# A change to a kernel

A Trainium2 kernel in raw Bass. Each change is traced through the code before it is run; then its result is given, and at the end why.

## The inputs

From the reference program:

~~~python
kernel_name = 'mk_audio_tower_d1_tok_audfeat1024_r4_892d62'
~~~

The reference program's inputs, by name, type and shape:

~~~text
x: float32 [128, 256, 8]
L0_tok_conv_w: float32 [8, 64, 16]
L0_tok_emb_w: float32 [256, 512]
L0_tok_emb_b: float32 [256]
L0_attn_Wq: float32 [256, 256]
L0_attn_bq: float32 [256]
L0_attn_Wl: float32 [256, 64]
L0_attn_bl: float32 [64]
L0_attn_Wk: float32 [64, 256]
L0_attn_bk: float32 [256]
L0_attn_Wv: float32 [64, 256]
L0_attn_bv: float32 [256]
L0_attn_Wo: float32 [256, 256]
L0_attn_bo: float32 [256]
L0_ffn_router_weight: float32 [16, 256]
L0_ffn_e_bias: float32 [16]
L0_ffn_gate_w: float32 [16, 128, 256]
L0_ffn_up_w: float32 [16, 128, 256]
L0_ffn_down_w: float32 [16, 256, 128]
L0_ffn_sh_gate_w: float32 [256, 256]
L0_ffn_sh_up_w: float32 [256, 256]
L0_ffn_sh_down_w: float32 [256, 256]
~~~

## The kernel

This version passes the check below. Parts that the changes do not touch are left out, as marked.

~~~python
from contextlib import ExitStack
import concourse.bass as bass
from concourse import mybir
F32 = mybir.dt.float32
F32R = mybir.dt.float32r
BF16 = mybir.dt.bfloat16
I32 = mybir.dt.int32
U32 = mybir.dt.uint32
ALU = mybir.AluOpType
ACT = mybir.ActivationFunctionType
AX_X = mybir.AxisListType.X
P = 128
TOK = 2048
SEQ = 16
D = 256
KD = D // P
CH = 512
NCH = TOK // CH
NT = CH // P
HC = 256
NHC = TOK // HC
HT = HC // P
NTT = TOK // P
STREAMS = 4
Q = 32
NQ = P // Q
NB = 2 * NQ * HT * 2
NE = 16
NSH = 2
NU = NE + NSH
NGRP, TOPG, TOPK = 4, 2, 4
# ... lines 32 to 35 left out
BIG = 3.4028234e38
R = TOK + P
# ... lines 38 to 65 stand in the diff
    for word in order.split():
        name, c = word.split(".")
        yield name, int(c)
def tower(nc, x_t, tok_w, attn_w, ffn_w, cols, rows, tri, ident, out_t, comb_d):
    at = {"end": (nc.sbuf_base + 63) // 64 * 64}
    def sb(name, shape, dt=F32, over=None, skip=0):
        size = 2 if dt == BF16 else 4
        for n in shape[1:]:
            size *= n
        start = at[over] + skip if over else at["end"]
        at[name] = start
        if not over:
            at["end"] += (size + 31) // 32 * 32
        assert start + size <= nc.sbuf_usable_end, (name, start, size)
        return nc.alloc_sbuf_tensor_at(name, shape, dt, offset=start)
    with ExitStack() as ctx:
        def sem(name):
            return ctx.enter_context(nc.semaphore(name))
        def pair(name):
            return sem(name + "0"), sem(name + "1")
        def psum(name, shape):
            return ctx.enter_context(nc.psum_tensor(name, shape, F32))
        xs = nc.dram_tensor("xs", (NE * R + P, ROW), F32, kind="Internal").ap()
        yr = nc.dram_tensor("yr", (TOK * TOPK, D), F32, kind="Internal").ap()
        ffn = sb("ffn", [P, NU, 3 * D])
        aw = sb("aw", [P, W_END])
        xn2t = sb("xn2t", [P, KD, TOK])
        hres = sb("hres", [P, NTT, D])
        w_tok = sb("w_tok", [P, D])
        ident_s = sb("ident_s", [P, P])
# ... lines 96 to 110 left out
        before = sb("before", [P, P], BF16)
        ones = sb("ones", [P, P], BF16)
        er1 = sb("er1", [P, NE])
        thr = sb("thr", [P, NE])
        upto = sb("upto", [P, NE, NE])
        kcol = sb("kcol", [P, 2])
        tok4 = sb("tok4", [P, NTT])
        rstd = sb("rstd", [P, STREAMS, 2, 6, HT])
        zero = sb("zero", [P, ROW])
        m_bf = sb("m_bf", [P, NTT, NE], BF16)
        m_sum = sb("m_sum", [P, NCH, NE], BF16)
        w_sel = sb("w_sel", [P, NTT, NE])
# ... lines 123 to 131 stand in the diff
            x_s.append(sb(f"x_s{i}", [P, HC]))
            xn.append(sb(f"xn{i}", [P, HT, D]))
# ... lines 134 to 141 left out
        p32 = [nc.alloc_sbuf_tensor_at(f"p32_{i}", [P, NB, Q], F32, offset=at[f"q_s{i}"]) for i in range(STREAMS)]
        emb_s = sb("emb_s", [P, 4 * (D + Q)], over="keo3")
        xn2 = [sb(f"xn2_{i}", [P, HT, ROW]) for i in range(NHC)]
# ... lines 145 to 149 left out
        def two(name, shape, dt=F32):
# ... lines 151 to 158 left out
        sel = two("sel", [P, NT, NE])
        slot = two("slot", [P, NT, NE])
# ... lines 161 to 167 stand in the diff
            size = 4
            for n in shape[1:]:
                size *= n
            at["b"] += (size + 31) // 32 * 32
            return t
        banks = psum("banks", [P, 8, 512])
        ps = [banks[:, 2 * i:2 * i + 2, :] for i in range(STREAMS)]
        sg_s = after("sg_s", [P, 2, CH])
        h_s = after("h_s", [P, 2, NSH, CH])
        xb = after("xb", [P, XB, 2, ROW])
# ... lines 178 to 193 stand in the diff
        ln_bn, ln_mv, ln_neg, ln_var, ln_rs, ln_nmr = (pair(x) for x in ("ln_bn", "ln_mv", "ln_neg", "ln_var", "ln_rs", "ln_nmr"))
        xn_done, xn_tr, xnt_done = (pair(x) for x in ("xn_done", "xn_tr", "xnt_done"))
        lat_mm, lat_done, q_mm, q_done = (sem(x) for x in ("lat_mm", "lat_done", "q_mm", "q_done"))
        kv_mm, k_done, v_done = (sem(x) for x in ("kv_mm", "k_done", "v_done"))
        sc_mm, sc_even, sc_done, sm_max, sm_sub, sm_exp, sm_sum, sm_rc = (
            sem(x) for x in ("sc_mm", "sc_even", "sc_done", "sm_max", "sm_sub", "sm_exp", "sm_sum", "sm_rc"))
        p_done, p_odd, pt_done, pv_half, pv_mm, ot_odd, ot_done = (sem(x) for x in ("p_done", "p_odd", "pt_done", "pv_half", "pv_mm", "ot_odd", "ot_done"))
# ... lines 201 to 212 stand in the diff
        block = ctx.enter_context(nc.Block())
        def bc(ap, n):
            return ap.unsqueeze(len(ap.shape)).to_broadcast([*ap.shape, n])
        def flat(ap):
            return ap.rearrange("p a b -> p (a b)")
        def spread(ap, n):
            return ap.unsqueeze(2).to_broadcast([ap.shape[0], ap.shape[1], n, ap.shape[2]])
        def tile_cols(t):
# ... lines 221 to 228 stand in the diff
            return banks[:, 2 * (c % STREAMS) + b, :]
# ... lines 230 to 240 stand in the diff
            return b.rearrange("p (x h i) -> p x h i", h=2, i=Q)[:, :, h, :]
        def blocks_of(i, b):
            return ot[i][:, :, :].rearrange("p m (t b r i) -> p (m t) b r i", b=2, r=2, i=Q)[:, :, b, :, :]
        def load_tab(engine, r, a, b, top):
            return nc.values_load_multi_w_load_instructions(
                tab[0:1, r, a:b], engines=[engine], min_val=0, max_val=top,
                skip_runtime_bounds_check_because="the table is clamped to this range where it is made")[1]
        @block.sync
        def _(sp):
            def load_x(c):
# ... lines 251 to 256 stand in the diff
            sp.dma_start(row[:, :], rows).then_inc(small_in, 16)
            sp.dma_start(ident_s[:, :], ident).then_inc(small_in, 16)
            sp.dma_start(tri_s[:, :], tri).then_inc(small_in, 16)
# ... lines 260 to 263 left out
            sp.wait_ge(pool_consts, 1)
            sp.dma_start(xs[NE * R:NE * R + P, :], zero[:, :]).then_inc(dummy_in, 16)
            for c in range(STREAMS, NHC):
# ... lines 267 to 299 stand in the diff
                if (s, c) in SCATTERED:
# ... lines 301 to 303 left out
            def step(s, c):
                i, n, b0, b1 = c % STREAMS, c + 1, bank(c, 0), bank(c, 1)
# ... lines 306 to 404 left out
                if s == "gu":
                    shared_gate_up(c // NSH, c % NSH)
# ... lines 407 to 418 stand in the diff
                    last = pe.matmul(out[:, t * NE:(t + 1) * NE], before[:, :], m_bf[:, c * NT + t, :], start=t == 0, stop=False, skip_group_check=True)
# ... lines 420 to 422 left out
                for d in range(c):
# ... lines 424 to 433 stand in the diff
                if n == 0:
                    pe.wait_ge(ffn_in, 16 * NU)
                    pe.wait_ge(lg_exp, NHC - 1)
# ... lines 437 to 492 stand in the diff
                                 start=True, stop=True)
# ... lines 494 to 498 left out
            for s, c in steps(PE_ORDER):
                step(s, c)
                if s == "lat" and c == 0:
# ... lines 502 to 534 stand in the diff
                i, n, b0, b1 = c % STREAMS, c + 1, bank(c, 0), bank(c, 1)
                if s == "relu":
                    act.wait_ge(h0_mm, n)
                    act.activation(hres[:, half_tiles(c), :], token_major(b0), ACT.Relu).then_inc(h0_done, 1)
# ... lines 539 to 582 left out
                if s == "lge":
                    if c // 2 > 1:
                        act.wait_ge(wj_done, c // 2 - 1)
                    act.wait_ge(lg_mm, n)
                    act.activation(flat(score[c // 2 % 2][:, c % 2 * HT:c % 2 * HT + HT, :]), b1[:, 0:HT * NE], ACT.Exp, scale=-1.0).then_inc(lg_exp, 1)
                if s == "si":
# ... lines 589 to 600 stand in the diff
                    act.wait_ge(y_out[p % YB], 32 * (p // YB))
                act.activation(ys[:, p % YB, :, :].rearrange("p j d -> p (j d)"), banks[:, 4 + p % 2, :], ACT.Copy).then_inc(y_done, 1)
            act.wait_ge(wtok_mm, 1)
            act.activation(w_tok[:, :], bank(1, 1)[:, 0:D], ACT.Copy).then_inc(wtok_done, 1)
# ... lines 605 to 635 stand in the diff
                i, n = c % STREAMS, c + 1
# ... lines 637 to 645 left out
            def step(s, c):
                i, n, b0, b1 = c % STREAMS, c + 1, bank(c, 0), bank(c, 1)
# ... lines 648 to 686 left out
                if s == "sl":
                    slots_of(c // 2, b1)
# ... lines 689 to 710 stand in the diff
                dve.tensor_tensor(brow[:, :], bank(STREAMS - 1, 1)[0:2, 0:D], row[0:2, D:2 * D], ALU.add).then_inc(brow_step, 1)
# ... lines 712 to 715 left out
            def groups_of(c):
                i = c % 2
                done = [(GROUP_OPS + EXPERT_OPS) * c]
                def follow(ins):
                    done[0] += 1
                    ins.then_inc(route, 1)
                    dve.wait_ge(route, done[0])
# ... lines 723 to 751 left out
                def follow(ins):
                    done[0] += 1
                    ins.then_inc(route, 1)
                    dve.wait_ge(route, done[0])
# ... lines 756 to 770 left out
                def follow(ins):
                    done[0] += 1
                    ins.then_inc(slot_step, 1)
                    dve.wait_ge(slot_step, done[0])
# ... lines 775 to 791 left out
            def weights_of(c):
                i = c % 2
                done = [WEIGHT_OPS * c]
                def follow(ins):
                    done[0] += 1
                    ins.then_inc(wj_step, 1)
                    dve.wait_ge(wj_step, done[0])
                w = w_sel[:, four(c), :]
                tot = rg[i][:, 2, :, 0]
# ... lines 801 to 807 left out
                follow(dve.tensor_tensor(by_rank, by_rank, spread(w_sel[:, four(c), :], TOPK), ALU.mult))
# ... lines 809 to 837 stand in the diff
                    dve.wait_ge(y_out[p % YB], 32 * (p // YB))
                for j in range(2):
                    last = dve.tensor_copy(yidx[:, p % YB, j:j + 1], xb[:, p % XB, j, :].bitcast(U32)[:, bass.ds(experts[j] + D, 1)])
                last.then_inc(yidx_done, 1)
# ... lines 842 to 872 left out
            for h in range(4):
                last = dve.tensor_scalar(bk_e[:, h, :], col[:, C_BK:C_BK + KD], hmask[:, h:h + 1], None, ALU.mult)
# ... lines 875 to 903 stand in the diff
                i, n = c % STREAMS, c + 1
                r = rstd[:, i, a, :, :]
                pool.wait_ge(ln_mv[a], n)
                pool.tensor_tensor(r[:, 0, :], mv[i][a][:, :, 1], r[:, 3, :], ALU.add).then_inc(ln_var[a], 1)
# ... lines 908 to 912 left out
            def step(s, c):
                if s in ("rs1", "rs2"):
                    norm(int(s == "rs2"), c)
                elif s == "iota":
                    iotas_of()
                else:
                    scatter(c // 2, int(s[1]))
            def scatter(c, t):
                pool.wait_ge(rows_ready, c + 1)
                if (c, t) in CLEAR_OF:
                    scores, values = CLEAR_OF[c, t]
                    pool.wait_ge(sc_mm, scores)
# ... lines 925 to 931 stand in the diff
                                                     ([[P, NE]], 0, 0, 400, NE), ([[0, 1]], 0, 1, 416, 1), ([[0, 1]], 0, P, 417, 1),
# ... lines 933 to 963 left out
    experts = []
# ... lines 965 to 969 left out
    ffn = np.stack([np.concatenate([halves(a.T), halves(b.T), d.T], 1) for a, b, d in experts])
# ... lines 971 to 980 left out
    out = nc.dram_tensor("out_t", (D, TOK), F32, kind="ExternalOutput").ap()
# ... lines 982 to 985 left out
~~~

## The check

Each version is built for the chip and then run in the instruction-level simulator with its race detector on. The run must end, and the outputs must be finite and agree with the reference within bounds. A version can fail by a data race, a semaphore race, a deadlock, NaN or inf, wrong values, a read of memory that it has not written, or a refusal by the build. The simulator fills memory that was never written with NaN and refuses most reads of bytes that still belong to an earlier tile.

## Change 1, to the kernel above

~~~diff
--- before.py
+++ after.py
@@ -38,28 +38,32 @@
 ROW = D + NE
 TILES = 80
 PAIRS = TILES // 2
+FULL = 32
+PAST2, PAST3 = 24, 32
 SKIP = 1 << 20
 C_BQ, C_BL, C_BK, C_BV, C_EVEN, C_ODD, NCOL = 0, 2, 3, 5, 7, 8, 9
 W_Q, W_L, W_K, W_V, W_O, W_R, W_END = 0, 512, 768, 1024, 1280, 1792, 1824
-XB, YB, XT = 6, 4, 3
-TB, OB = 6, 4
-GROUP_OPS, EXPERT_OPS, SLOT_OPS, WEIGHT_OPS, TAB_OPS = 11, 4, 5, 8, 9
+XB, YB, XT = 6, 8, 3
+YL, TB, OB = 8, 4, 3
+GROUP_OPS, EXPERT_OPS, SLOT_OPS, WEIGHT_OPS, TAB_OPS = 11, 4, 5, 8, (18, 16)
 PE_ORDER = """h0.0 h0.1 h0.2 tr1.0 h0.3 lat.0 tr1.1 q.0 lat.1 tr1.2 kv.0 q.1 lat.2 q.2 sc.0 kv.1 tr1.3 kv.2 sc.1 lat.3 sc.2 q.3 pv.0 kv.3 pv.1 wo.0 sc.3
 wo.1 h0.4 pv.2 tr2.0 h0.5 lg.0 tr2.1 wo.2 lg.1 pv.3 h0.6 tr1.4 tr1.5 tr2.2 lat.4 wo.3 lg.2 q.4 rank.1 lat.5 kv.4 tr2.3 tr1.6 h0.7 q.5 lg.3
 sc.4 lat.6 q.6 tr1.7 kv.5 lat.7 kv.6 rank.3 sc.5 pv.4 sc.6 q.7 wo.4 kv.7 pv.5 sc.7 tr2.4 wo.5 lg.4 pv.6 wo.6 tr2.5 pv.7 lg.5 wo.7 tr2.6 lg.6
-gu.0 rank.5 tr2.7 gu.1 lg.7 gu.2 sd.0 gu.3 rank.7 gu.4 gu.5 tab.7 gu.6 sd.1 gu.7 sd.2 sd.3"""
+gu.0 rank.5 tr2.7 gu.1 lg.7 gu.2 sd.0 tab.5 gu.3 rank.7 gu.4 sd.1 gu.5 sd.2"""
 ACT_ORDER = """relu.0 relu.1 xn1.0 relu.2 te1.0 xn1.1 relu.3 late.0 xn1.2 te1.1 qe.0 late.1 xn1.3 te1.2 ve.0 ke.0 late.2 qe.1 qe.2 sel.0 ve.1 ke.1 exp.0
 ke.2 sel.1 te1.3 ve.2 p32.0 late.3 exp.1 sel.2 qe.3 p32.1 ps.0 exp.2 ke.3 ps.1 ve.3 p32.2 sel.3 xn2.0 relu.4 exp.3 ps.2 te2.0 xn2.1 relu.5
 lge.0 p32.3 te2.1 xn1.4 lge.1 xn1.5 ps.3 xn2.2 relu.6 te1.4 te1.5 te2.2 late.4 xn1.6 lge.2 qe.4 xn2.3 late.5 ve.4 ke.4 te2.3 relu.7 qe.5
 lge.3 te1.6 sel.4 late.6 xn1.7 qe.6 te1.7 ve.5 exp.4 late.7 ke.5 p32.4 ve.6 ke.6 sel.5 ps.4 sel.6 exp.5 qe.7 exp.6 ve.7 p32.5 ke.7 p32.6
-ps.5 xn2.4 sel.7 te2.4 exp.7 lge.4 ps.6 p32.7 xn2.5 te2.5 ps.7 xn2.6 lge.5 te2.6 lge.6 xn2.7 si.0 te2.7 si.1 lge.7 si.2 si.3 si.4 si.5 si.6
-si.7"""
+ps.5 xn2.4 sel.7 te2.4 exp.7 lge.4 ps.6 p32.7 xn2.5 te2.5 ps.7 xn2.6 lge.5 te2.6 lge.6 xn2.7 si.0 te2.7 si.1 lge.7 si.2 si.3 si.4 si.5"""
 DVE_ORDER = """ln1.0 ln1.1 ln1.2 ln1.3 iota.0 smx.0 sum.0 brow.0 smx.1 T.0 sum.1 smx.2 T.1 ps2.0 sum.2 ps2.1 dn2.0 T.2 smx.3 dn2.1 sum.3 ps2.2 ln1.4 ln1.5
 T.3 dn2.2 rtA.1 ps2.3 ln1.6 rtB.1 dn2.3 sl.1 wj.1 ln1.7 rtA.3 smx.4 rtB.3 sum.4 sl.3 T.4 wj.3 smx.5 ps2.4 smx.6 sum.5 dn2.4 T.5 sum.6 T.6
-ps2.5 smx.7 dn2.5 sum.7 ps2.6 T.7 dn2.6 ps2.7 rtA.5 dn2.7 rtB.5 sl.5 gm.0 wj.5 gm.1 rtA.7 gm.2 rtB.7 sa.0 sl.7 gm.3 tb.7 gm.4 wj.7 tc.7 gm.5
-gm.6 sa.1 gm.7 sa.2 sa.3"""
+ps2.5 smx.7 dn2.5 sum.7 ps2.6 T.7 dn2.6 ps2.7 rtA.5 dn2.7 rtB.5 sl.5 gm.0 tb.5 gm.1 rtA.7 gm.2 rtB.7 tc.5 sa.0 sl.7 gm.3 wj.5 gm.4 sa.1
+tb.7 gm.5 wj.7 sa.2"""
 POOL_ORDER = """rs1.0 rs1.1 rs1.2 rs1.3 iota.0 rs2.0 rs2.1 rs1.4 rs1.5 rs2.2 rs1.6 rs2.3 s0.1 rs1.7 s1.1 s2.1 s3.1 s0.3 rs2.4 s1.3 rs2.5 s2.3 rs2.6 s3.3
 rs2.7 s0.5 s1.5 s2.5 s3.5 s0.7 s1.7 s2.7 s3.7"""
+TABLE_AT = 3
+SUM_AT = {32 + 2 * c: c for c in range(4)}
+ADD_AT = {29 + n: [(n // 2, 2 * (n % 2)), (n // 2, 2 * (n % 2) + 1)] for n in range(11)}
 CLEAR_OF = {(0, 0): (4, 4), (0, 1): (5, 4), (0, 3): (7, 5), (1, 1): (8, 6), (1, 2): (8, 7), (1, 3): (8, 8)}
 SCATTERED = {('sc', 4): 1, ('sc', 5): 3, ('pv', 5): 5, ('pv', 6): 6, ('pv', 7): 7}
 def steps(order):
@@ -123,9 +127,19 @@
         wj = sb("wj", [P, NTT, TOPK])
         idx = sb("idx", [P, NTT, TOPK], U32)
         cnt = sb("cnt", [P, 3, NE])
-        tab_f = sb("tab_f", [P, 4])
+        tab_f = sb("tab_f", [P, 2, 4])
         tab = sb("tab", [1, 2, TILES], I32)
         zrow = sb("zrow", [1, NE], I32)
+        tiles_e = sb("tiles_e", [P, 3, NE])
+        len_e = sb("len_e", [P, 3, NE])
+        sum_e = sb("sum_e", [P, 3, NE])
+        at_e = sb("at_e", [P, 3, NE])
+        low_e = sb("low_e", [P, 3, NE])
+        used_e = sb("used_e", [P, 2, NE])
+        mem_e = sb("mem_e", [P, 3, NE])
+        past_e = sb("past_e", [P, 3, NE])
+        val_e = sb("val_e", [P, 3, NE])
+        reg_e = sb("reg_e", [P, NE])
         at["phase"] = at["end"]
         x_s, xn, q_s, xnt, keo, v_s, sd, lat, ot, pt = ([] for _ in range(10))
         for i in range(STREAMS):
@@ -161,7 +175,7 @@
         slots = two("slots", [P, NT, 8])
         which = two("which", [P, NT, TOPK, NE])
         jay = two("jay", [P, NT, NE])
-        grid = sb("grid", [P, NE, NE])
+        grid = sb("grid", [P, 3, NE, NE], over="keo3", skip=2304)
         at["b"] = at["phase"]
         def after(name, shape, dt=F32):
             t = sb(name, shape, dt, over="b")
@@ -178,16 +192,17 @@
         xts = after("xts", [P, XT, 2, KD, P])
         g_s = after("g_s", [P, 2, 2, P])
         hb = after("hb", [P, 2, 2, P])
-        hts = after("hts", [P, 2, 2, P])
+        wgu = after("wgu", [P, 2, 2, 2 * D])
         ys = after("ys", [P, YB, 2, D])
         yidx = after("yidx", [P, YB, 2], U32)
-        at["b"] = at["xb"]
-        yl = after("yl", [P, NTT, TOPK, D])
-        acc = after("acc", [P, TB, D])
-        part = after("part", [P, TB, D])
-        out_s = after("out_s", [P, OB, KD, HC])
+        assert at["b"] <= at["grid"]
+        yl = after("yl", [P, YL, TOPK, D])
+        out_s = sb("out_s", [P, OB, KD, HC], over="aw")
+        part = sb("part", [P, NT, D], over="xn2t")
+        acc = sb("acc", [P, TB, D], over="xn2t", skip=4 * TOK)
+        assert NT * D <= 3 * CH and TB * D <= 3 * CH and OB * KD * HC <= W_END
         tok_in, small_in, aw_in, dummy_in, zero_in = (sem(x) for x in ("tok_in", "small_in", "aw_in", "dummy_in", "zero_in"))
-        x_in, scat, ffn_in = [sem(f"x_in{i}") for i in range(STREAMS)], pair("scat"), sem("ffn_in")
+        x_in, scat, ffn_in = [sem(f"x_in{i}") for i in range(STREAMS)], [sem(f"scat{i}") for i in range(NCH)], sem("ffn_in")
         iotas, consts, masks, pool_consts, half_done = (sem(x) for x in ("iotas", "consts", "masks", "pool_consts", "half_done"))
         wtok_mm, wtok_done, brow_mm, brow_step, brow_done = (sem(x) for x in ("wtok_mm", "wtok_done", "brow_mm", "brow_step", "brow_done"))
         h0_mm, h0_done = sem("h0_mm"), sem("h0_done")
@@ -201,12 +216,14 @@
         wo_mm, h1_done, lg_mm, lg_exp = (sem(x) for x in ("wo_mm", "h1_done", "lg_mm", "lg_exp"))
         route, sel_done, rank_mm, slot_step, slot_done, rows_ready, scattered = (
             sem(x) for x in ("route", "sel_done", "rank_mm", "slot_step", "slot_done", "rows_ready", "scattered"))
-        wj_step, wj_done, cnt_mm, tab_step, tab_tr, tab_done = (sem(x) for x in ("wj_step", "wj_done", "cnt_mm", "tab_step", "tab_tr", "tab_done"))
+        wj_step, wj_done, cnt_mm, tab_step, tab_tr, tab_done, zrow_done = (
+            sem(x) for x in ("wj_step", "wj_done", "cnt_mm", "tab_step", "tab_tr", "tab_done", "zrow_done"))
         sh_mm, sh_silu, sh_gated, sh_down, sh_added = (sem(x) for x in ("sh_mm", "sh_silu", "sh_gated", "sh_down", "sh_added"))
         xb_in = [sem(f"xb_in{i}") for i in range(XB)]
         y_out = [sem(f"y_out{i}") for i in range(YB)]
-        tx, xt_done, gu_mm, g_done, h_done, th, ht_done, dn_mm, y_done, yidx_done = (
-            sem(x) for x in ("tx", "xt_done", "gu_mm", "g_done", "h_done", "th", "ht_done", "dn_mm", "y_done", "yidx_done"))
+        tx, xt_done, gu_mm, g_done, h_done, dn_mm, y_done, yidx_done = (
+            sem(x) for x in ("tx", "xt_done", "gu_mm", "g_done", "h_done", "dn_mm", "y_done", "yidx_done"))
+        wgu_done = pair("wgu_done")
         yl_in = [sem(f"yl_in{i}") for i in range(NTT)]
         acc_step, acc_done, part_done, acc_mm, out_done = (sem(x) for x in ("acc_step", "acc_done", "part_done", "acc_mm", "out_done"))
         stored = [sem(f"stored{i}") for i in range(OB)]
@@ -221,8 +238,10 @@
             return slice(t * P, t * P + P)
         def four(c):
             return slice(c * NT, c * NT + NT)
-        def h_bank(p):
-            return banks[:, 3 + p % 2 * 3, 0:2 * P]
+        def x_bank(p):
+            return banks[:, p % 2 * 3, :]
+        def gu_bank(p):
+            return banks[:, 1 + p % 2, :].rearrange("p (j a n) -> p j a n", j=2, a=2)
         def half_tiles(c):
             return slice(c * HT, c * HT + HT)
         def bank(c, b):
@@ -230,11 +249,18 @@
         def token_major(b):
             return b.rearrange("p (t d) -> p t d", d=D)
         def sum_bank(c):
-            return banks[:, (0, 3, 6, 7)[c % OB], :].rearrange("p (k n) -> p k n", k=KD)
-        def columns(expert):
+            return banks[:, 6 + c % 2, :].rearrange("p (k n) -> p k n", k=KD)
+        def gu_columns(expert):
             w = ffn[:, :, :].rearrange("p u n -> p (u n)")
-            gu = w[:, bass.ds((expert + NSH) * 3 * D, 2 * D)].rearrange("p (a k i) -> p k a i", a=2, k=KD)
-            return gu, w[:, bass.ds((expert + NSH) * 3 * D + 2 * D, D)]
+            return w[:, bass.ds((expert + NSH) * 3 * D, 2 * D)]
+        def down_columns(expert):
+            w = ffn[:, :, :].rearrange("p u n -> p (u n)")
+            return w[:, bass.ds((expert + NSH) * 3 * D + 2 * D, D)]
+        def sh_banks(n):
+            first = n % NSH * (4 if n < NSH * (NCH - 1) else 2)
+            return banks[:, first:first + 2, :]
+        def sd_bank(j, b):
+            return banks[:, 2 + 4 * b if j < NCH - 1 else 4 + b, :]
         def of_pair(i, j0, j1):
             return ps[i].rearrange("p b (x j) -> p (b x) j", j=Q)[:, :, j0:j1]
         def of_head(b, h):
@@ -251,6 +277,12 @@
                 if c >= STREAMS:
                     sp.wait_ge(h0_mm, c - STREAMS + 1)
                 sp.dma_start(x_s[c % STREAMS][:, :], x_t[:, c * HC:(c + 1) * HC]).then_inc(x_in[c % STREAMS], 16)
+            def load_results(t, pairs):
+                for s in range(YB):
+                    sp.wait_ge(y_out[s], 32 * (pairs // YB))
+                if t >= YL:
+                    sp.wait_ge(acc_done, t - YL + 1)
+                sp.dma_start(yl[:, t % YL, :, :], yr[t * P * TOPK:(t + 1) * P * TOPK, :].rearrange("(p j) d -> p j d", j=TOPK)).then_inc(yl_in[t], 16)
             sp.dma_start(emb_s[:, :], tok_w).then_inc(tok_in, 16)
             load_x(0)
             sp.dma_start(col[:, :], cols).then_inc(small_in, 16)
@@ -267,33 +299,33 @@
                 load_x(c)
             for u in range(NU):
                 sp.dma_start(ffn[:, u, :], ffn_w[u]).then_inc(ffn_in, 16)
-            sp.wait_ge(tab_done, 2)
-            at_e = nc.values_load_multi_w_load_instructions(
-                zrow[0:1, :], engines=[sp.engine], min_val=0, max_val=NE * R,
-                skip_runtime_bounds_check_because="e * R + a count of at most TOK tokens")[1]
-            for e in range(NE):
-                sp.dma_start(xs[bass.ds(at_e[e], P), :], zero[:, :]).then_inc(zero_in, 16)
-            for i in range(2):
-                sp.wait_ge(scat[i], 16 * NT * TOPK * (NCH // 2))
-            sp.wait_ge(zero_in, 16 * NE)
-            sp.wait_ge(dummy_in, 16)
-            sp.wait_ge(slot_step, SLOT_OPS * NCH)
+            sp.wait_ge(tab_done, 1)
+            for i in range(NCH - 1):
+                sp.wait_ge(scat[i], 16 * NT * TOPK)
             for p in range(PAIRS):
+                if p == FULL // 2:
+                    sp.wait_ge(zrow_done, 1)
+                    ends = nc.values_load_multi_w_load_instructions(
+                        zrow[0:1, :], engines=[sp.engine], min_val=0, max_val=NE * R,
+                        skip_runtime_bounds_check_because="e * R + a count of at most TOK tokens")[1]
+                    for e in range(NE):
+                        sp.dma_start(xs[bass.ds(ends[e], P), :], zero[:, :]).then_inc(zero_in, 16)
+                    sp.wait_ge(tab_done, 2)
+                    sp.wait_ge(scat[NCH - 1], 16 * NT * TOPK)
+                    sp.wait_ge(zero_in, 16 * NE)
+                    sp.wait_ge(dummy_in, 16)
                 base = load_tab(sp.engine, 1, 2 * p, 2 * p + 2, NE * R)
                 if p >= XB:
                     sp.wait_ge(tx, p - XB + 1)
                     sp.wait_ge(yidx_done, p - XB + 1)
                 for j in range(2):
                     sp.dma_start(xb[:, p % XB, j, :], xs[bass.ds(base[j], P), :]).then_inc(xb_in[p % XB], 16)
-            for s in range(YB):
-                sp.wait_ge(y_out[s], 32 * (PAIRS // YB))
-            for t in range(NTT):
-                sp.dma_start(yl[:, t, :, :], yr[t * P * TOPK:(t + 1) * P * TOPK, :].rearrange("(p j) d -> p j d", j=TOPK)).then_inc(yl_in[t], 16)
-            for c in range(NHC):
-                sp.wait_ge(out_done, c + 1)
-                sp.dma_start(out_t[:, :, c * HC:(c + 1) * HC], out_s[:, c % OB, :, :]).then_inc(stored[c % OB], 16)
+                if p >= PAIRS - 2 * NT:
+                    load_results(p - (PAIRS - 2 * NT), PAST2)
+            for t in range(2 * NT, NTT):
+                load_results(t, PAST3 if t < 3 * NT else PAIRS)
             for i in range(OB):
-                sp.wait_ge(stored[i], 16 * (NHC // OB))
+                sp.wait_ge(stored[i], 16 * len(range(i, NHC, OB)))
         @block.tensor
         def _(pe):
             def turn(s, c):
@@ -407,12 +439,13 @@
                 if s == "sd":
                     shared_down(c)
                 if s == "tab":
-                    table(bank(NHC - 1, 1))
+                    table(c // 2 - 2, b1)
             def ranks(c, b):
                 pe.wait_ge(sel_done, c + 1)
-                if c == NCH - 1:
-                    for d in range(NCH):
-                        last = pe.matmul(b[:, 0:NE], ones[:, :], m_sum[:, d, :], start=d == 0, stop=d == NCH - 1)
+                for x, chunks in enumerate(((2, 3) if c == 2 else (4,) if c == 3 else ())):
+                    for d in range(chunks):
+                        last = pe.matmul(b[:, x * NE:(x + 1) * NE], ones[:, :], m_sum[:, d, :], start=d == 0, stop=d == chunks - 1)
+                if c >= 2:
                     last.then_inc(cnt_mm, 1)
                 out = b[:, P:P + NT * NE]
                 for t in range(NT):
@@ -424,10 +457,11 @@
                     last = pe.matmul(out, ones[:, :], m_sum[:, d, :].unsqueeze(1).to_broadcast([P, NT, NE]), start=False, stop=d == c - 1,
                                      skip_group_check=True)
                 last.then_inc(rank_mm, 1)
-            def table(b):
-                pe.wait_ge(tab_step, TAB_OPS)
+            def table(i, b):
+                pe.wait_ge(tab_step, sum(TAB_OPS[:i + 1]))
+                n = (FULL, TILES - FULL)[i]
                 for j in range(2):
-                    last = pe.transpose(b[0:1, 2 * P + j * P:2 * P + j * P + TILES], tab_f[0:TILES, j:j + 1], ident_s[0:TILES, 0:TILES])
+                    last = pe.transpose(b[0:1, 2 * P + j * P:2 * P + j * P + n], tab_f[0:n, i, j:j + 1], ident_s[0:n, 0:n])
                 last.then_inc(tab_tr, 1)
             def shared_gate_up(j, u):
                 n = j * NSH + u
@@ -437,56 +471,70 @@
                     pe.wait_ge(h1_done, NHC - 1)
                 if n >= 2:
                     pe.wait_ge(sh_gated, n - 1)
+                if n == NSH * (NCH - 1):
+                    pe.wait_ge(xt_done, PAIRS)
+                    pe.wait_ge(h_done, PAIRS)
                 pe.wait_ge(xnt_done[1], 2 * j + 2)
                 for a in range(2):
                     for k in range(KD):
-                        last = pe.matmul(ps[2 * u][:, a, :], ffn[:, u, a * D + k * P:a * D + k * P + P], xn2t[:, k, j * CH:(j + 1) * CH], start=k == 0, stop=k == 1)
+                        last = pe.matmul(sh_banks(n)[:, a, :], ffn[:, u, a * D + k * P:a * D + k * P + P], xn2t[:, k, j * CH:(j + 1) * CH], start=k == 0, stop=k == 1)
                     last.then_inc(sh_mm, 1)
             def shared_down(j):
                 pe.wait_ge(sh_gated, NSH * (j + 1))
                 if j == 0:
                     pe.wait_ge(h1_done, NHC)
-                elif j == 1:
-                    pe.wait_ge(slot_done, NCH)
-                    pe.wait_ge(tab_done, 2)
                 else:
-                    pe.wait_ge(sh_added, j - 1)
+                    pe.wait_ge(sh_added, j)
+                if j == NCH - 1:
+                    pe.wait_ge(y_done, PAIRS)
                 for t in range(NT):
                     for u in range(NSH):
-                        last = pe.matmul(token_major(bank(1 + t // 2 * 2, j % 2))[:, t % 2, :], h_s[:, j % 2, u, tile_cols(t)], ffn[:, u, 2 * D:3 * D],
+                        last = pe.matmul(token_major(sd_bank(j, t // 2))[:, t % 2, :], h_s[:, j % 2, u, tile_cols(t)], ffn[:, u, 2 * D:3 * D],
                                          start=u == 0, stop=u == 1)
                 last.then_inc(sh_down, 1)
             def transpose_x(p):
                 pe.wait_ge(xb_in[p % XB], 32 * (p // XB + 1))
-                if p:
-                    pe.wait_ge(xt_done, p)
+                if p > 1:
+                    pe.wait_ge(xt_done, p - 1)
                 for j in range(2):
                     for k in range(KD):
-                        last = pe.transpose(banks[:, 0, (j * KD + k) * P:(j * KD + k + 1) * P], xb[:, p % XB, j, k * P:(k + 1) * P], ident_s[:, :])
+                        last = pe.transpose(x_bank(p)[:, (j * KD + k) * P:(j * KD + k + 1) * P], xb[:, p % XB, j, k * P:(k + 1) * P], ident_s[:, :])
                 last.then_inc(tx, 1)
-            def gate_up(p, w):
+            def gate_up(p):
                 pe.wait_ge(xt_done, p + 1)
+                for j in range(2):
+                    pe.wait_ge(wgu_done[j], p + 1)
                 if p > 1:
                     pe.wait_ge(h_done, p - 1)
                 for j in range(2):
-                    for k in range(KD):
-                        last = pe.matmul(banks[:, 1 + p % 2, j * D:(j + 1) * D].rearrange("p (a i) -> p a i", a=2), xts[:, p % XT, j, k, :], w[j][0][:, k, :, :],
-                                         start=k == 0, stop=k == 1)
+                    for a in range(2):
+                        for k in range(KD):
+                            last = pe.matmul(gu_bank(p)[:, j, a, :], wgu[:, p % 2, j, (a * KD + k) * P:(a * KD + k) * P + P], xts[:, p % XT, j, k, :],
+                                             start=k == 0, stop=k == 1)
                 last.then_inc(gu_mm, 1)
-            def transpose_h(p):
+            def down(p, w):
                 pe.wait_ge(h_done, p + 1)
-                if p > 1:
-                    pe.wait_ge(ht_done, p - 1)
-                for j in range(2):
-                    last = pe.transpose(h_bank(p)[:, j * P:(j + 1) * P], hb[:, p % 2, j, :], ident_s[:, :])
-                last.then_inc(th, 1)
-            def down(p, w):
-                pe.wait_ge(ht_done, p + 1)
                 if p > 1:
                     pe.wait_ge(y_done, p - 1)
                 for j in range(2):
-                    last = pe.matmul(banks[:, 4 + p % 2, j * D:(j + 1) * D], hts[:, p % 2, j, :], w[j][1], start=True, stop=True)
+                    last = pe.matmul(banks[:, 4 + p % 2, j * D:(j + 1) * D], hb[:, p % 2, j, :], w[j], start=True, stop=True)
                 last.then_inc(dn_mm, 1)
+            def sum_half(c):
+                sources = (acc, part) if c >= NHC - 2 else (acc,)
+                pe.wait_ge(acc_done, HT * (c + 1))
+                if c >= NHC - 2:
+                    pe.wait_ge(part_done, HT * (c - NHC + 3))
+                if c >= 2:
+                    pe.wait_ge(out_done, c - 1)
+                for t in range(HT):
+                    for k in range(KD):
+                        for a, src in enumerate(sources):
+                            out, data = sum_bank(c)[:, k, tile_cols(t)], src[:, (c * HT + t) % NT, k * P:(k + 1) * P]
+                            if len(sources) == 1:
+                                last = pe.transpose(out, data, ident_s[:, :])
+                            else:
+                                last = pe.matmul(out, data, ident_s[:, :], start=a == 0, stop=a == 1)
+                last.then_inc(acc_mm, HT)
             pe.wait_ge(tok_in, 16)
             for i in range(4):
                 last = pe.matmul(bank(1, 1)[i * Q:i * Q + Q, 0:D], emb_s[:, 4 * D + i * Q:4 * D + i * Q + Q], emb_s[:, i * D:i * D + D],
@@ -502,33 +550,36 @@
                     for k in range(KD):
                         last = pe.matmul(bank(STREAMS - 1, 1)[0:2, 0:D], col[:, C_BV + k:C_BV + k + 1].to_broadcast([P, 2]), aw[:, W_O + k * D:W_O + k * D + D], start=k == 0, stop=k == 1)
                     last.then_inc(brow_mm, 1)
-            pe.wait_ge(tab_done, 2)
-            pe.wait_ge(sh_added, NCH)
+            pe.wait_ge(tab_done, 1)
+            pe.wait_ge(slot_done, NCH - 1)
             transpose_x(0)
             transpose_x(1)
             held = {}
-            held[0] = [columns(e) for e in load_tab(pe.engine, 0, 0, 2, NE - 1)]
+            held[0] = [down_columns(e) for e in load_tab(pe.engine, 0, 0, 2, NE - 1)]
             for p in range(PAIRS):
-                gate_up(p, held[p])
+                if p == 1:
+                    pe.wait_ge(sh_added, NCH - 1)
+                gate_up(p)
                 if p + 1 < PAIRS:
-                    held[p + 1] = [columns(e) for e in load_tab(pe.engine, 0, 2 * p + 2, 2 * p + 4, NE - 1)]
+                    if p + 1 == FULL // 2:
+                        pe.wait_ge(tab_done, 2)
+                    held[p + 1] = [down_columns(e) for e in load_tab(pe.engine, 0, 2 * p + 2, 2 * p + 4, NE - 1)]
                 if p + 2 < PAIRS:
                     transpose_x(p + 2)
                 if p:
                     down(p - 1, held[p - 1])
-                transpose_h(p)
+                if p == TABLE_AT:
+                    table(1, bank(NHC - 1, 1))
+                if p in SUM_AT:
+                    sum_half(SUM_AT[p])
             down(PAIRS - 1, held[PAIRS - 1])
-            pe.wait_ge(y_done, PAIRS)
-            for t in range(NTT):
-                c = t // HT
-                pe.wait_ge(acc_done, t + 1)
-                pe.wait_ge(part_done, t + 1)
-                if c >= OB:
-                    pe.wait_ge(out_done, c - OB + 1)
-                for k in range(KD):
-                    for a, src in enumerate((acc, part)):
-                        last = pe.matmul(sum_bank(c)[:, k, tile_cols(t % HT)], src[:, t % TB, k * P:(k + 1) * P], ident_s[:, :], start=a == 0, stop=a == 1)
-                last.then_inc(acc_mm, 1)
+            for u in range(NSH):
+                shared_gate_up(NCH - 1, u)
+            sum_half(4)
+            sum_half(5)
+            shared_down(NCH - 1)
+            sum_half(6)
+            sum_half(7)
         @block.scalar
         def _(act):
             def step(s, c):
@@ -589,12 +640,12 @@
                     if c >= 2:
                         act.wait_ge(sh_gated, c - 1)
                     act.wait_ge(sh_mm, 2 * c + 1)
-                    act.activation(sg_s[:, c % 2, :], ps[2 * (c % 2)][:, 0, :], ACT.Silu).then_inc(sh_silu, 1)
+                    act.activation(sg_s[:, c % 2, :], sh_banks(c)[:, 0, :], ACT.Silu).then_inc(sh_silu, 1)
             def evict_x(p):
                 act.wait_ge(tx, p + 1)
                 if p >= XT:
                     act.wait_ge(gu_mm, p - XT + 1)
-                act.activation(xts[:, p % XT, :, :, :].rearrange("p j k n -> p (j k n)"), banks[:, 0, :], ACT.Copy).then_inc(xt_done, 1)
+                act.activation(xts[:, p % XT, :, :, :].rearrange("p j k n -> p (j k n)"), x_bank(p), ACT.Copy).then_inc(xt_done, 1)
             def evict_y(p):
                 act.wait_ge(dn_mm, p + 1)
                 if p >= YB:
@@ -605,31 +656,47 @@
             act.wait_ge(consts, 2)
             for s, c in steps(ACT_ORDER):
                 step(s, c)
+            def fetch_gu(p):
+                if p == FULL // 2:
+                    act.wait_ge(tab_done, 2)
+                expert = load_tab(act.engine, 0, 2 * p + 1, 2 * p + 2, NE - 1)[0]
+                if p > 1:
+                    act.wait_ge(gu_mm, p - 1)
+                act.activation(wgu[:, p % 2, 1, :], gu_columns(expert), ACT.Copy).then_inc(wgu_done[1], 1)
+            def store_half(c):
+                act.wait_ge(acc_mm, HT * (c + 1))
+                if c >= OB:
+                    act.wait_ge(stored[c % OB], 16 * (c // OB))
+                act.activation(out_s[:, c % OB, :, :], sum_bank(c), ACT.Copy).then_inc(out_done, 1)
+                act.wait_ge(out_done, c + 1)
+                act.dma_start(out_t[:, :, c * HC:(c + 1) * HC], out_s[:, c % OB, :, :]).then_inc(stored[c % OB], 16)
+            act.wait_ge(tab_done, 1)
+            fetch_gu(0)
+            fetch_gu(1)
             evict_x(0)
             evict_x(1)
             for p in range(PAIRS):
                 act.wait_ge(gu_mm, p + 1)
                 if p > 1:
                     act.wait_ge(h_done, p - 1)
-                act.activation(g_s[:, p % 2, :, :], banks[:, 1 + p % 2, :].rearrange("p (j a i) -> p j a i", j=2, a=2)[:, :, 0, :], ACT.Silu).then_inc(g_done, 1)
+                act.activation(g_s[:, p % 2, :, :], gu_bank(p)[:, :, 0, :], ACT.Silu).then_inc(g_done, 1)
                 if p + 2 < PAIRS:
                     evict_x(p + 2)
+                    fetch_gu(p + 2)
                 if p:
                     evict_y(p - 1)
+                if p in SUM_AT:
+                    store_half(SUM_AT[p])
             evict_y(PAIRS - 1)
-            def store_half(c):
-                act.wait_ge(acc_mm, HT * (c + 1))
-                if c >= OB:
-                    act.wait_ge(stored[c % OB], 16 * (c // OB))
-                act.activation(out_s[:, c % OB, :, :], sum_bank(c), ACT.Copy).then_inc(out_done, 1)
-            for t in range(NTT):
+            step("si", NHC - 2)
+            step("si", NHC - 1)
+            store_half(4)
+            store_half(5)
+            for t in range(3 * NT, NTT):
                 act.wait_ge(yl_in[t], 16)
-                if t >= TB:
-                    act.wait_ge(acc_mm, t - TB + 1)
-                act.activation(part[:, t % TB, :], yl[:, t, 3, :], ACT.Copy, scale=wj[:, t, 3:4]).then_inc(part_done, 1)
-                if t % HT == HT - 1 and t > HT:
-                    store_half(t // HT - 1)
-            store_half(NHC - 1)
+                act.activation(part[:, t % NT, :], yl[:, t % YL, 3, :], ACT.Copy, scale=wj[:, t, 3:4]).then_inc(part_done, 1)
+            store_half(6)
+            store_half(7)
         @block.vector
         def _(dve):
             def norm_stats(a, c):
@@ -689,22 +756,24 @@
                 if s == "wj":
                     weights_of(c // 2)
                 if s == "tb":
-                    table(b1)
+                    (first_tiles if c < NHC - 1 else other_tiles)(b1)
                 if s == "tc":
-                    dve.wait_ge(tab_tr, 1)
-                    dve.tensor_copy(tab[0:1, :, :], bank(NHC - 1, 1)[0:1, 2 * P:4 * P].rearrange("p (r k) -> p r k", r=2)[:, :, 0:TILES]).then_inc(tab_done, 1)
+                    i = c // 2 - 2
+                    dve.wait_ge(tab_tr, i + 1)
+                    lo, n = (0, FULL) if i == 0 else (FULL, TILES - FULL)
+                    dve.tensor_copy(tab[0:1, :, lo:lo + n], b1[0:1, 2 * P:4 * P].rearrange("p (r k) -> p r k", r=2)[:, :, 0:n]).then_inc(tab_done, 1)
                 if s == "gm":
                     j, u = c // NSH, c % NSH
                     dve.wait_ge(sh_silu, c + 1)
                     dve.wait_ge(sh_mm, 2 * c + 2)
                     if j > 1:
                         dve.wait_ge(sh_down, j - 1)
-                    dve.tensor_tensor(h_s[:, j % 2, u, :], sg_s[:, u, :], ps[2 * u][:, 1, :], ALU.mult).then_inc(sh_gated, 1)
+                    dve.tensor_tensor(h_s[:, j % 2, u, :], sg_s[:, u, :], sh_banks(c)[:, 1, :], ALU.mult).then_inc(sh_gated, 1)
                 if s == "sa":
                     dve.wait_ge(sh_down, c + 1)
                     for b in range(2):
                         out = hres[:, c * NT + b * HT:c * NT + b * HT + HT, :]
-                        last = dve.tensor_tensor(out, token_major(bank(2 * b + 1, c % 2)), out, ALU.add)
+                        last = dve.tensor_tensor(out, token_major(sd_bank(c, b)), out, ALU.add)
                     last.then_inc(sh_added, 1)
             def bias_row():
                 dve.wait_ge(brow_mm, 1)
@@ -809,29 +878,76 @@
                 follow(dve.tensor_reduce(wj[:, four(c), :], by_rank, AX_X, ALU.add))
                 dve.sem_inc(wj_done, 1)
                 assert done[0] == WEIGHT_OPS * (c + 1)
-            def table(b):
+            def running(i, n, done):
+                def follow(ins):
+                    done[0] += 1
+                    ins.then_inc(tab_step, 1)
+                    dve.wait_ge(tab_step, done[0])
+                num, tot, low, mem, past, val = (x[:, 0:n, :] for x in (len_e, sum_e, low_e, mem_e, past_e, val_e))
+                g = grid[:, 0:n, :, :]
+                follow(dve.tensor_tensor(g, upto[:, :, :].unsqueeze(1).to_broadcast([P, n, NE, NE]), spread(num, NE), ALU.mult))
+                follow(dve.tensor_reduce(tot, g, AX_X, ALU.add))
+                for x in range(1, n):
+                    follow(dve.tensor_scalar(tot[:, x, :], tot[:, x, :], tot[:, x - 1, NE - 1:NE], None, ALU.add))
+                dve.tensor_scalar(past, tot, kcol[:, 0:1], None, ALU.is_le)
+                follow(dve.tensor_tensor(low, tot, num, ALU.subtract))
+                dve.tensor_scalar(mem, low, kcol[:, 0:1], None, ALU.is_le)
+                follow(dve.tensor_tensor(val, at_e[:, 0:n, :], low, ALU.subtract))
+                dve.tensor_tensor(mem, mem, past, ALU.subtract)
+                follow(dve.scalar_tensor_tensor(val, val, float(P), reg_e[:, :].unsqueeze(1).to_broadcast([P, n, NE]), ALU.mult, ALU.add))
+                dve.tensor_tensor(val, val, mem, ALU.mult)
+                follow(dve.tensor_tensor(mem, mem, thr[:, :].unsqueeze(1).to_broadcast([P, n, NE]), ALU.mult))
+                dve.tensor_reduce(tab_f[:, i, 2:3], mem.rearrange("p n e -> p (n e)"), AX_X, ALU.add)
+                follow(dve.tensor_reduce(tab_f[:, i, 3:4], val.rearrange("p n e -> p (n e)"), AX_X, ALU.add))
+                dve.tensor_scalar(tab_f[:, i, 0:1], tab_f[:, i, 2:3], 1.0 / P, float(NE - 1), ALU.mult, ALU.min)
+                follow(dve.tensor_scalar(tab_f[:, i, 3:4], tab_f[:, i, 3:4], kcol[:, 1:2], 0.0, ALU.add, ALU.min))
+                follow(dve.tensor_scalar(tab_f[:, i, 1:2], tab_f[:, i, 3:4], float(NE * R), None, ALU.add))
+            def tiles_of(out, counts, n, follow):
+                g = grid[:, 0:n, :, :]
+                follow(dve.tensor_tensor(g, bc(counts, NE), thr[:, :].unsqueeze(1).unsqueeze(1).to_broadcast([P, n, NE, NE]), ALU.is_gt))
+                follow(dve.tensor_reduce(out, g, AX_X, ALU.add))
+            def first_tiles(b):
                 done = [0]
                 def follow(ins):
                     done[0] += 1
                     ins.then_inc(tab_step, 1)
                     dve.wait_ge(tab_step, done[0])
-                n_e, c_e, s_e = (cnt[:, j, :] for j in range(3))
                 dve.wait_ge(cnt_mm, 1)
-                follow(dve.tensor_copy(n_e, b[:, 0:NE]))
-                dve.scalar_tensor_tensor(zrow[0:1, :], cnt[0:1, 0, :], -1.0, er1[0:1, :], ALU.add, ALU.add).then_inc(tab_done, 1)
-                follow(dve.tensor_tensor(grid[:, :, :], bc(n_e, NE), thr[:, :].unsqueeze(1).to_broadcast([P, NE, NE]), ALU.is_gt))
-                follow(dve.tensor_reduce(c_e, grid[:, :, :], AX_X, ALU.add))
-                follow(dve.tensor_tensor(grid[:, :, :], upto[:, :, :], c_e.unsqueeze(1).to_broadcast([P, NE, NE]), ALU.mult))
-                follow(dve.tensor_reduce(s_e, grid[:, :, :], AX_X, ALU.add))
-                past, jump = grid[:, 0, :], grid[:, 1, :]
-                dve.tensor_scalar(past, s_e, kcol[:, 0:1], None, ALU.is_le)
-                follow(dve.tensor_scalar(jump, c_e, -float(P), float(R), ALU.mult, ALU.add))
-                follow(dve.tensor_tensor(jump, past, jump, ALU.mult))
-                dve.tensor_reduce(tab_f[:, 2:3], past, AX_X, ALU.add)
-                follow(dve.tensor_reduce(tab_f[:, 3:4], jump, AX_X, ALU.add))
-                dve.tensor_scalar(tab_f[:, 0:1], tab_f[:, 2:3], float(NE - 1), None, ALU.min)
-                follow(dve.tensor_scalar(tab_f[:, 1:2], tab_f[:, 3:4], kcol[:, 1:2], float(NE * R), ALU.add, ALU.min))
-                assert done[0] == TAB_OPS
+                dve.tensor_scalar(reg_e[:, :], er1[:, :], -1.0 - NE * R, None, ALU.add)
+                dve.tensor_copy(cnt[:, 0, :], b[:, 0:NE])
+                dve.tensor_scalar(cnt[:, 1, :], b[:, NE:2 * NE], 1.0 - P, None, ALU.add)
+                dve.memset(at_e[:, 0, :], 0.0)
+                follow(dve.tensor_copy(cnt[:, 2, :], b[:, NE:2 * NE]))
+                tiles_of(tiles_e[:, :, :], cnt[:, :, :], 3, follow)
+                two, full = tiles_e[:, 0, :], tiles_e[:, 1, :]
+                dve.tensor_copy(at_e[:, 1, :], two)
+                follow(dve.tensor_tensor(len_e[:, 0, :], two, full, ALU.min))
+                follow(dve.tensor_tensor(len_e[:, 1, :], full, len_e[:, 0, :], ALU.subtract))
+                running(0, 2, done)
+                num, tot, used = len_e[:, 0:2, :], sum_e[:, 0:2, :], used_e[:, :, :]
+                follow(dve.tensor_scalar(used, tot, -float(FULL), 0.0, ALU.add, ALU.max))
+                follow(dve.tensor_tensor(used, used, num, ALU.min))
+                follow(dve.tensor_tensor(used, num, used, ALU.subtract))
+                assert done[0] == TAB_OPS[0], done
+            def other_tiles(b):
+                done = [TAB_OPS[0]]
+                def follow(ins):
+                    done[0] += 1
+                    ins.then_inc(tab_step, 1)
+                    dve.wait_ge(tab_step, done[0])
+                dve.wait_ge(cnt_mm, 2)
+                follow(dve.tensor_copy(cnt[:, 0, :], b[:, 0:NE]))
+                dve.scalar_tensor_tensor(zrow[0:1, :], cnt[0:1, 0, :], -1.0, er1[0:1, :], ALU.add, ALU.add).then_inc(zrow_done, 1)
+                two, three, four_c = tiles_e[:, 0, :], tiles_e[:, 2, :], tiles_e[:, 1, :]
+                tiles_of(tiles_e[:, 1:2, :], cnt[:, 0:1, :], 1, follow)
+                dve.tensor_copy(at_e[:, 0, :], used_e[:, 0, :])
+                dve.tensor_copy(at_e[:, 2, :], three)
+                dve.tensor_tensor(len_e[:, 0, :], two, used_e[:, 0, :], ALU.subtract)
+                dve.tensor_tensor(len_e[:, 2, :], four_c, three, ALU.subtract)
+                follow(dve.tensor_tensor(at_e[:, 1, :], two, used_e[:, 1, :], ALU.add))
+                follow(dve.tensor_tensor(len_e[:, 1, :], three, at_e[:, 1, :], ALU.subtract))
+                running(1, 3, done)
+                assert done[0] == sum(TAB_OPS), done
             def where(p, experts):
                 dve.wait_ge(xb_in[p % XB], 32 * (p // XB + 1))
                 if p >= YB:
@@ -875,29 +991,51 @@
             last.then_inc(consts, 1)
             for s, c in steps(DVE_ORDER):
                 step(s, c)
+            def fetch_gu(p):
+                if p == FULL // 2:
+                    dve.wait_ge(tab_done, 2)
+                held[p] = load_tab(dve.engine, 0, 2 * p, 2 * p + 2, NE - 1)
+                if p > 1:
+                    dve.wait_ge(gu_mm, p - 1)
+                dve.tensor_copy(wgu[:, p % 2, 0, :], gu_columns(held[p][0])).then_inc(wgu_done[0], 1)
+            def steps_of(c, j, t):
+                if c < NHC - 2:
+                    return 2 * 3 * c + 2 * (j - 1) + t % HT + 1
+                return 2 * 3 * (NHC - 2) + 4 * (j - 1) + t % NT + 1
+            def add_results(c, j, ranks):
+                for t in (c * HT, c * HT + 1):
+                    if j == 0:
+                        dve.wait_ge(yl_in[t], 16)
+                        if t >= TB:
+                            dve.wait_ge(acc_mm, t - TB + 1)
+                    else:
+                        dve.wait_ge(acc_step, steps_of(c, j, t))
+                    dve.scalar_tensor_tensor(acc[:, t % TB, :], yl[:, t % YL, j, :], wj[:, t, j:j + 1], hres[:, t, :] if j == 0 else acc[:, t % TB, :],
+                                             ALU.mult, ALU.add).then_inc(acc_done if j == ranks - 1 else acc_step, 1)
+            held = {}
+            dve.wait_ge(tab_done, 1)
+            fetch_gu(0)
+            fetch_gu(1)
             for p in range(PAIRS):
-                experts = load_tab(dve.engine, 0, 2 * p, 2 * p + 2, NE - 1)
                 dve.wait_ge(g_done, p + 1)
                 if p > 1:
-                    dve.wait_ge(th, p - 1)
-                dve.tensor_tensor(hb[:, p % 2, :, :], g_s[:, p % 2, :, :], banks[:, 1 + p % 2, :].rearrange("p (j a i) -> p j a i", j=2, a=2)[:, :, 1, :],
-                                  ALU.mult).then_inc(h_done, 1)
-                dve.wait_ge(th, p + 1)
-                if p > 1:
                     dve.wait_ge(dn_mm, p - 1)
-                dve.tensor_copy(flat(hts[:, p % 2, :, :]), h_bank(p)).then_inc(ht_done, 1)
-                where(p, experts)
-            for t in range(0, NTT, 2):
-                for j in range(TOPK - 1):
-                    for x in (t, t + 1):
-                        if j == 0:
-                            dve.wait_ge(yl_in[x], 16)
-                            if x >= TB:
-                                dve.wait_ge(acc_mm, x - TB + 1)
-                        else:
-                            dve.wait_ge(acc_step, 4 * (t // 2) + 2 * (j - 1) + x - t + 1)
-                        dve.scalar_tensor_tensor(acc[:, x % TB, :], yl[:, x, j, :], wj[:, x, j:j + 1], hres[:, x, :] if j == 0 else acc[:, x % TB, :],
-                                                 ALU.mult, ALU.add).then_inc(acc_done if j == TOPK - 2 else acc_step, 1)
+                dve.tensor_tensor(hb[:, p % 2, :, :], g_s[:, p % 2, :, :], gu_bank(p)[:, :, 1, :], ALU.mult).then_inc(h_done, 1)
+                where(p, held[p])
+                if p == TABLE_AT:
+                    step("tc", NHC - 1)
+                if p + 2 < PAIRS:
+                    fetch_gu(p + 2)
+                for c, j in ADD_AT.get(p, ()):
+                    add_results(c, j, TOPK)
+            for j in (2, 3):
+                add_results(5, j, TOPK)
+            for c in (NHC - 2, NHC - 1):
+                step("gm", c)
+            step("sa", NCH - 1)
+            for j in range(TOPK - 1):
+                for c in (6, 7):
+                    add_results(c, j, TOPK - 1)
         @block.gpsimd
         def _(pool):
             def norm(a, c):
@@ -925,7 +1063,7 @@
                     pool.wait_ge(pv_mm, values)
                 for j in range(TOPK):
                     pool.indirect_dma_start(xs, bass.IndirectOffsetOnAxis(ap=idx[:, c * NT + t, j:j + 1], axis=0), xn2[2 * c + t // HT][:, t % HT, :], None,
-                                            bounds_check=NE * R - 1, oob_is_err=False).then_inc(scat[c % 2], 16)
+                                            bounds_check=NE * R - 1, oob_is_err=False).then_inc(scat[c], 16)
                 pool.sem_inc(scattered, 1)
             def iotas_of():
                 for pattern, base, per_row, a, n in (([[1, P]], 0, -1, 0, P), ([[1, NE], [-1, NE]], 0, 0, P, NE * NE), ([[R, NE]], 1, 0, 384, NE),
~~~

### Trace

1. Hunks in order.
- Constants: FULL, PAST2, PAST3, YB 8, YL 8, TB 4, OB 3, TAB_OPS (18, 16). The orders drop gu.6/7, si.6/7, gm.6/7, sd.3 and sa.3. `SUM_AT` and `ADD_AT` are new.
- Tiles: nine [P, 2 or 3, NE] tiles plus `reg_e`, and `grid` over keo3. `wgu` replaces `hts`. `yl` is an 8-slot ring. `out_s` lies over `aw`; `part` and `acc` lie over `xn2t`.
- Semaphores: `scat` per chunk, `zrow_done`, `wgu_done`; `th` and `ht_done` removed.
- PSUM: `x_bank` 0/3, `gu_bank` 1/2, `sh_banks`, `sd_bank`, `sum_bank` 6/7.
- SP: first 16 pairs load before chunk 3's scatter ends; `load_results` added.
- PE: two tables, gate/up with weights stationary, `sum_half`, and a tail with chunk 3's shared experts.
- ACT: `fetch_gu`, `store_half` with its DMA, late si.6/7.
- DVE: `first_tiles`, `other_tiles`, `add_results`, late gm.6/7 and sa.3.
- Pool: `scat[c]`.

2. Do the tile bounds hold? Three chunks give 512*3*4 = 6144 rows. Full tiles number at least (6144 - 16*127)/128 = 32.1, so 33, and FULL = 32 reads real rows only. Tiles holding rows of two chunks: if they do not fill the first 32, at most one more per expert follows, 32 + 16 = 48 = 2*PAST2. Otherwise at most (4096+2032)/128, 47. Three chunks: at most 63 ≤ 64. All: at most 79 ≤ 80. The bounds hold.

3. Are the table values right? Taking `er1` as e*R+1, as `zrow` implies, `reg_e` = e*R - NE*R. For low ≤ k < tot, `val` is (at-low)*128 + e*R - NE*R; adding 128k and NE*R gives e*R + (at+k-low)*128. Past the end, min 0 leaves NE*R, the dummy rows. In table 2 the segments start at used0, two+used1 and three, the leftovers. Each `follow` comes before a dependent read: `mem` minus `past` has no wait of its own, but the next `follow` on `val` covers it.

4. TAB_OPS. `running(0,2)`: 2 + 1 + low, val, stt, mem, reduce, scalar, scalar = 10. `first_tiles`: 1 + 2 + 2 + 10 + 3 = 18. `running(1,3)` is 11; `other_tiles`: 1 + 2 + 2 + 11 = 16. Both asserts hold.

5. Can early reads of `xs` meet chunk 3's scatter or the zero fills? Full tiles stay below count3; later rows and zero fills lie above. `scat[0..2]` are each waited at 256. The dummy and zero waits precede pair 16. No overlap.

6. PSUM. `transpose_x(0)` writes bank 0 after sd.2's `sh_gated` 6, so gu.4's readers are done. `transpose_x(1)` writes bank 3 after `tab_done` 1 and `slot_done` 3. `gate_up(1)` writes bank 2 after `sh_added` 3. The tail puts gu.6/7 on banks 0-3 after `xt_done` 40 and `h_done` 40, and sd.3 on banks 4/5 after `y_done` 40. Bank 7's table at p=3 is copied before `tab_done` 2, which PE awaits before pair 16. These close.

7. Overlays. `acc` starts at byte 8192 of `xn2t`, k=1 tokens 0..1023; `part` is k=0 tokens 0..1023. Chunk 3 reads tokens 1536..2047 only. `out_s` uses 1536 of 1824 floats of `aw`, after attention. `grid` is written after rank.5, which follows wo.7 in PE order. The after-tiles add up to 92992 bytes, but keo3's offset rests on lines left out, so the assert cannot be formed.

8. Deadlock? DVE at p=29 needs `yl_in[0..1]`, which SP issues by p=33 needing `tx` and `yidx_done` 28; `where(29)` has already been issued. At p=33, t=4 and 5 need `acc_mm` 1 and 2 from `sum_half(0)` at PE p=32, whose `acc_done` 2 arrives at DVE p=30. At p=37, t=9 needs SP past p=39 with `yidx_done` 34: available. At p=39, t=11 needs `acc_mm` 8 from `sum_half(3)` at p=38. Reload t=8 needs `acc_done` 1. `sum_half(5)` needs `out_done` 4, already made. No cycle.

9. `acc_step` counts: six halves by 2*3 = 36. For t=12, j=1 waits 37 and j=2 waits 41, the increments made by its j=0 and j=1. Correct. These waits are on DVE's own operations even with other DVE operations between, so the code treats a same-engine read after write as needing a semaphore.

10. Who orders the moved sa.3 before the reads of `hres`? The old PE line `pe.wait_ge(sh_added, NCH)` stood before the whole pair loop, so DVE's later additions came after sa.3 through PE. It is now `pe.wait_ge(sh_added, NCH - 1)` at p=1, which covers sa.0 to sa.2 only.

11. The tail on DVE: `step("sa", NCH - 1)` issues b=0, writing `hres[:, 12:14, :]`, then b=1, writing `hres[:, 14:16, :]`, with `last.then_inc(sh_added, 1)` making 4. Next, `add_results(6, 0, 3)` reads `hres[:, 12, :]` as in1. Its waits are `yl_in[12]` ≥ 16 and `acc_mm` ≥ 9.

12. Does either wait imply sa.3? `acc_mm` 9 and 10 come from `sum_half(4)`, 11 and 12 from `sum_half(5)`, both issued by PE before `shared_down(NCH - 1)`. `yl_in[12]` follows `y_out` for all 40 pairs and `acc_done` 5, neither behind sa.3. No printed line waits for `sh_added` 4: `shared_down(3)` waits for 3. For t=14 and 15 the waits are `acc_mm` 11 and 12, again too early.

13. Does the Vector queue close it? It is strict FIFO, which orders issue. The Trainium skill's page "VectorE: DVE Perf Modes" says the drain between Vector operations does not make a same-engine read after write safe; a semaphore removes the hazard. It also reports one intervening operation removing the stale read on the chip: b=1 lies between b=0's write and the read of tile 12, and t=12, 13 lie before tile 14. Values may therefore come out right, yet no semaphore orders the accesses, and the race detector judges order. The suspicion stands on every schedule.

14. Other tail accesses: gm.6/7 write `h_s`, and PE waits `sh_gated` 8. `part` is waited by `part_done`. `store_half` waits its own `out_done` before the DMA. `ys` reuse waits 32*(p//8). No second fault there.

15. Weighing: tables, banks, rings and waits hold as far as printed. The certain gap is DVE's read of `hres` tiles 12..15 straight after sa.3, with nothing waiting for `sh_added` 4. The forecast is a data race on `hres` in the tail; the remaining doubt is whether the detector accepts same-engine program order.

Verdict before the run: it fails with a data race (chance of passing: 21 in 100).

### Result

The version failed with a data race.

~~~text
RaceCondition: Single-core race (core 0)
READ(hres_52) without proper synchronization with prior op WRITE(hres_52) which is DVE instruction #661, but this READ is only synchronized with DVE instructions through #660.
Prior Instruction I-8278 : DVE TensorTensor wait:S[sh_down]>=4 out=[dt.float32@hres_52_set+3072:[[4096, 128], [1, 512]]] in=[dt.float32@banks_set+2048:[[4096, 128], [1, 512]], dt.float32@hres_52_set+3072:[[4096, 128], [1, 512]]] op=AluOpType.add 
Current Instruction I-8282 : DVE TensorScalarPtr wait:S[acc_mm]>=9 out=[dt.float32@acc_212_set:[[1024, 128], [1, 256]]] in=[dt.float32@yl_209_set+4096:[[8192, 128], [1, 256]], dt.float32@wj_81_set+48:[[64, 128], [1, 1]], dt.float32@hres_52_set+3072:[[4096, 128], [1, 256]]] op0=AluOpType.mult reverse0=False op1=AluOpType.add reverse1=False apply_transpose=False is_tensor_scalar_addr=False is_scalar_tensor_tensor=True is_tensor_tensor_scan=False negate_second_output=False  update:S[acc_step]++1
~~~

## Trying a fix

Steps 10 to 13 found it. Write #661 (I-8278) is the b=0 addition of `sa.3`; I-8282 reads `hres` tile 12 at offset 3072, synchronized through #660. `acc_mm` 9 precedes it. A repair can make DVE wait for `sh_added` 4, once, before both halves' additions.

~~~diff
--- before.py
+++ after.py
@@ -1034,4 +1034,5 @@
                 step("gm", c)
             step("sa", NCH - 1)
+            dve.wait_ge(sh_added, NCH)
             for j in range(TOPK - 1):
                 for c in (6, 7):
~~~

The increment to 4 sits on the b=1 addition, which the in-order Vector engine completes after b=0, so the wait covers tiles 12 to 15 before either half is read. It follows its own producer and adds no increment, so no count or cycle changes. Tiles 0 to 11 are covered through PE's wait for 3. The remaining risk is a second fault hidden behind the tail race, in the last sums, stores or values. Chance of passing: 86 in 100.

The patched version passed the check.

The run confirms that the added wait closes the race and that nothing behind it fails; not run on a chip. The patch cures the fault: `sh_added` 4 is raised by the second addition, and the in-order Vector queue puts the first before it. It gives up only the chance for the sums of tiles 12 to 15 to start before that addition completes; the move of sa.3 to the tail stays.

## Why change 1 failed

The rule is the checker's: on the Vector queue order is not completion, and a read there needs an explicit drain or a wait on an increment that implies the write has completed. That may be the writer's own increment or, as for the b=0 addition here, which carries none, that of a later compute instruction on the same in-order queue. Before the change, PE's `pe.wait_ge(sh_added, NCH)` ahead of the pair loop, carried back by the semaphores that DVE awaits there, supplied that. The VectorE page measured one intervening DVE operation as removing the stale read; the second sa addition lies between here, so likely only the checker objects; not run on a chip.

The trace in hindsight. Steps 10 to 12 decided it and hold: the lowered wait, the tail read, and the finding that neither `yl_in[12]` nor `acc_mm` 9 implies sa.3. One step is inexact: step 7 sets the 92992 bytes of all the after-tiles against the assert, but `assert at["b"] <= at["grid"]` stands before `yl`, so it bounds only the 92992 - 32768 = 60224 bytes before it. Recounted: TAB_OPS 18 and 16, the tile bounds 33, 47, 63 and 79, the total of 92992 bytes, the `acc_step` values 37 and 41. The result settles the doubt of steps 13 and 15: for these two Vector instructions the detector does not accept same-engine order. Step 7's `grid` bound rested on left-out lines, and step 3 assumed the contents of `er1`; the patched version, which differs from the failing one by one wait, passed with both. The trace named no second fault, and none showed.

To carry over. When a read-modify-write is moved next to its reader on the same Vector queue, or a cross-engine wait's count is lowered, check that some wait or explicit drain before each reader still implies that the write has completed, a wait through the writer's own increment or that of a later compute instruction on its in-order queue.
